# A change to a kernel

A Trainium2 kernel in raw Bass. Each change is traced through the code before it is run; then its result is given, and at the end why.

## The inputs

From the reference program:

~~~python
kernel_name = 'mk_macaron_d1_jaxref_r8_beb9ea'
_drawn_inputs = setup_inputs
def setup_inputs(seed: int=0):
    np.random.seed(seed)
    _w = jnp.asarray
    def _L0_attn_setup():
        import jax, jax.numpy as jnp
        import numpy as np
        D_MODEL = 128
        N_HEAD = 16
        HEAD_DIM = D_MODEL // N_HEAD
        EPS = 1e-06
        B, T = (4, 128)
        def _eml(x, agg, eps=EPS):
            return jnp.log(jnp.abs(x) + eps) - jnp.log(agg + eps)
        def _split_heads(t):
            b, s, _ = t.shape
            return t.reshape(b, s, N_HEAD, HEAD_DIM).transpose(0, 2, 1, 3)
        key = jax.random.key(seed)
        k0, k1, k2, k3 = jax.random.split(key, 4)
        x = jax.random.normal(k0, (B, T, D_MODEL), dtype=jnp.float32)
        bound = 0.1 / np.sqrt(D_MODEL)
        w_qkv = jax.random.uniform(k1, (3 * D_MODEL, D_MODEL), jnp.float32, -bound, bound)
        w_ky = jax.random.uniform(k2, (D_MODEL, D_MODEL), jnp.float32, -bound, bound)
        w_proj = jax.random.uniform(k3, (D_MODEL, D_MODEL), jnp.float32, -bound, bound)
        return {'x': x, 'w_qkv': w_qkv, 'w_ky': w_ky, 'w_proj': w_proj}
    _L0_attn_in = _L0_attn_setup()
    def _L0_ffn_setup():
        import jax, jax.numpy as jnp
        import numpy as np
        S, N, D, F, E = (256, 8, 128, 512, 8)
        STD = 0.02
        key = jax.random.key(seed)
        ks = jax.random.split(key, 5)
        x = jax.random.normal(ks[0], (S, N, D), dtype=jnp.float32)
        Wg = jax.random.normal(ks[1], (E, D), dtype=jnp.float32) * STD
        W1 = jax.random.normal(ks[2], (E, F, D), dtype=jnp.float32) * STD
        b1 = jnp.zeros((E, F), dtype=jnp.float32)
        W2 = jax.random.normal(ks[3], (E, D, F), dtype=jnp.float32) * STD
        b2 = jnp.zeros((E, D), dtype=jnp.float32)
        return {'x': x, 'Wg': Wg, 'W1': W1, 'b1': b1, 'W2': W2, 'b2': b2}
    _L0_ffn_in = _L0_ffn_setup()
    _d = {'L0_attn_x': _L0_attn_in['x'], 'L0_attn_w_qkv': _L0_attn_in['w_qkv'], 'L0_attn_w_ky': _L0_attn_in['w_ky'], 'L0_attn_w_proj': _L0_attn_in['w_proj'], 'L0_ffn_Wg': _L0_ffn_in['Wg'], 'L0_ffn_W1': _L0_ffn_in['W1'], 'L0_ffn_b1': _L0_ffn_in['b1'], 'L0_ffn_W2': _L0_ffn_in['W2'], 'L0_ffn_b2': _L0_ffn_in['b2']}
    _x0 = _d['L0_attn_x']
    _d['L0_attn_x'] = jax.random.normal(jax.random.fold_in(jax.random.key(seed), 1), (4, 512, 128), dtype=_x0.dtype)
    del _x0
    return _d
def setup_inputs(seed=0):
    import zlib
    import numpy as np
    out = dict(_drawn_inputs(seed))
    spreads = {'L0_ffn_b1': (0.0, 0.8), 'L0_ffn_b2': (0.0, 0.457)}
    factors = {'L0_attn_w_qkv': 8.0,
     'L0_attn_w_ky': 8.0,
     'L0_attn_w_proj': 8.0,
     'L0_ffn_Wg': 2.965,
     'L0_ffn_W1': 5.925,
     'L0_ffn_W2': 5.367}
    for name, (base, spread) in spreads.items():
        noise = np.random.default_rng([zlib.crc32(name.encode()), seed]).standard_normal(out[name].shape)
        drawn = base * np.exp(spread * noise) if base else spread * noise
        out[name] = jnp.asarray(drawn.astype(out[name].dtype))
    for name, factor in factors.items():
        out[name] = (out[name] * factor).astype(out[name].dtype)
    return out
~~~

## The kernel

This version passes the check below. Parts that the changes do not touch are left out, as marked.

~~~python
import numpy as np
import concourse.bass as bass
from concourse import mybir
from contextlib import ExitStack
P = 128
NT = 16
NB, TB = 4, 4
SEQ = TB * P
# ... lines 9 to 14 stand in the diff
NS = NT + E - 1
H, HD = 16, 8
HP = H // 2
TERMS = 3
Q_TERMS = (0, 0, 1, 1, 0, 2)
K_TERMS = (0, 1, 0, 1, 2, 0)
KROWS = HD * len(Q_TERMS)
EXP_AND_LN = 6
EPS = 1e-6
LN_EPS = 1e-5
SCALE = float(1.0 / np.sqrt(HD))
CLIP = 15.0 / SCALE
MASKED = -3.0e4
STEPS = NB * HP
# ... lines 29 to 34 left out
QUAD = 32
# ... lines 36 to 42 left out
GROUPS = -(-NS // 4)
# ... lines 44 to 54 left out
END_STEP = (NB - 1) * HP + X_AT + 2
LN_PARTS = ((0, 0, 2), (0, 2, 4), (1, 0, 2), (1, 2, 4), (2, 0, 3), (2, 3, 4))
LN_EARLY = (NB - 1) * HP + LAG - 1 + HP
TURN_EARLY = (NB - 1) * HP + N_AT + 1
# ... lines 59 to 65 left out
    return sum(leaving(u) is not None for u in range(v))
def build(nc, x_in, wattn_in, wg_in, w1_in, w2_in, b2_in, out):
    f32, bf16, u32, i32 = mybir.dt.float32, mybir.dt.bfloat16, mybir.dt.uint32, mybir.dt.int32
    ALU, ACT, AX = mybir.AluOpType, mybir.ActivationFunctionType, mybir.AxisListType.X
    ds = bass.ds
    ctx = ExitStack()
    with ctx:
        def sb(name, shape, dt=f32):
            return ctx.enter_context(nc.sbuf_tensor(name, shape, dt))
        def sem(name):
            return ctx.enter_context(nc.semaphore(name))
        X = sb("X", [P, NT, P])
        R1 = sb("R1", [P, 8192])
        W1 = R1[:, 0:RING * W1_W].rearrange("p (r n) -> p r n", r=RING)
        W2 = R1[:, RING * W1_W:RING * W1_W + E * F]
        XN2 = R1[:, 0:2048].rearrange("p (n d) -> p n d", n=NT)
# ... lines 82 to 88 left out
        OT = R1[:, 7488:8000]
        QREM = OT
        stats = R1[:, 8000:8096].rearrange("p (n s) -> p n s", n=NT)
        mv = R1[:, 8096:8128].rearrange("p (n s) -> p n s", n=NT)
        lnt = R1[:, 8128:8192].rearrange("p (k n) -> p k n", k=4)
        R2 = sb("R2", [P, 4608])
        R2W = R2[:, :].rearrange("p (r n) -> p r n", r=3)[:, 0:3:2, 0:HEAD_W]
        R2B = R2[:, :].bitcast(bf16).rearrange("p (r t n) -> p r t n", r=3, t=TERMS)
# ... lines 97 to 107 stand in the diff
        BL = R3[0:E, 12544:12672]
        BR = R3[0:E, 12672:12800]
        BT = R3[0:E, 13824:14016].bitcast(bf16).rearrange("p (t n) -> p t n", t=TERMS)
        XT = R3[:, 14784:15808].rearrange("p (r n) -> p r n", r=2)
        T3 = R3[:, 16384:24576]
        sh = T3[:, 0:128].rearrange("p (n e) -> p n e", n=NT)
        ex = T3[:, 128:256].rearrange("p (n e) -> p n e", n=NT)
        cand = T3[:, 256:384].rearrange("p (n e) -> p n e", n=NT)
        posm = T3[:, 384:512].rearrange("p (n e) -> p n e", n=NT)
        ntc = T3[:, 512:640].rearrange("p (e j) -> p e j", e=E)
        bsm = T3[:, 640:704].rearrange("p (e j) -> p e j", e=E)
# ... lines 119 to 131 stand in the diff
        VF = sb("V", [P, NT * H * (HD + 1) + QUAD])
        V = VF[:, 0:NT * H * (HD + 1)].rearrange("p (n h c) -> p n h c", n=NT, h=H)
        QPS = sb("QPS", [P, 2, HP, SEQ], bf16)
        QB = QPS[:, :, :, :].rearrange("p r q n -> p (r q n)")[:, 0:2 * TERMS * 2 * SEQ]\
            .rearrange("p (r t n) -> p r t n", r=2, t=TERMS)
        SP3 = (R2B[:, 0], R2B[:, 1], R2B[:, 2], QB[:, 0], QB[:, 1], R2B[:, 0])
        CL3 = sb("CL3", [P, 2, SEQ])
        CL = [R2[:, 1536 + a:1536 + a + 2 * n].rearrange("p (r n) -> p r n", r=2)
              for a, n in ((0, P), (2 * P, 2 * P), (6 * P, 3 * P))] + [CL3]
        WA = sb("WA", [P, 5, P])
        WG = sb("WG", [P, E])
        ident = sb("ident", [P, P])
        tri = sb("tri", [P, P])
        ones = sb("ones", [P, P])
        MA = sb("MA", [P, SEQ])
        MB = sb("MB", [P, 5 * P], i32)
        utri = sb("utri", [P, P], bf16)
        onesb = sb("onesb", [P, P], bf16)
        em8 = sb("em8", [P, E])
        erow = sb("erow", [P, E])
        j128 = sb("j128", [P, NT])
        lower8 = sb("lower8", [P, E, E])
        slot_no = sb("slot_no", [P, NS])
        seen = sb("seen", [P, TB])
# ... lines 156 to 166 stand in the diff
        s_wa = sem("attn_weights_loaded")
        s_w1 = [sem(f"w1_ring_{k}_loaded") for k in range(RING)]
        s_w2 = sem("w2_loaded")
        s_b = sem("biases_loaded")
        s_bt = sem("bias_terms_ready")
        s_bd = sem("bias_terms_stored")
        s_bs = sem("bias_rows_loaded")
        s_z = sem("zero_tile_ready")
# ... lines 175 to 177 left out
        s_c0 = sem("const_fill")
# ... lines 179 to 188 left out
        s_oh = sem("onehot_ready")
        s_rk = sem("ranks_ready")
        s_pos = sem("positions_ready")
        s_sct = sem("rows_scattered")
        s_xs = [[sem(f"slots_{r}_{g}_loaded") for g in range(GROUPS)] for r in range(2)]
        s_px = sem("slot_transposed")
        s_vx = sem("slot_t_copied")
        s_up = sem("up_done")
# ... lines 197 to 204 stand in the diff
        s_rem = sem("remainder_ready")
        s_lo = sem("terms_ready")
        s_mid = sem("second_term_ready")
        s_stk = [sem(f"stack_{i}_written") for i in range(6)]
        s_qv = sem("qv_done")
        s_qc = sem("q_copied")
        s_vc = sem("v_copied")
        s_pa = sem("ly_ready")
# ... lines 213 to 261 left out
        def half(w):
            return slice(w * 2 * SEQ, (w + 1) * 2 * SEQ)
        def spread(a, axis, n):
            shape = list(a.shape)
            shape[axis] = n
# ... lines 267 to 269 left out
        block = ctx.enter_context(nc.Block())
        def rows_of(terms, term):
            return [t for t in range(len(terms)) if terms[t] == term]
        def load_x(engine, r, slots):
            for s0 in range(slots[0], slots[-1] + 1, 4):
                group = range(s0, min(s0 + 4, slots[-1] + 1))
                rows = [engine.value_load(srow[0:1, s:s + 1], min_val=0, max_val=E * E_ROWS - P)
                        for s in group]
# ... lines 278 to 286 stand in the diff
                engine.dma_start(xs_d[ds(row, P), :], Z).then_inc(s_zd, 16)
        @block.sync
        def _(sp):
            for b in range(NB):
                sp.dma_start(X[:, b * TB:(b + 1) * TB, :],
                             x_in[b * SEQ:(b + 1) * SEQ, :].rearrange("(n p) d -> p n d", p=P))\
                    .then_inc(s_x[b], 16)
            sp.dma_start(WG[:, :], wg_in).then_inc(s_wg, 16)
            sp.dma_start(BL, b2_in).then_inc(s_b, 16)
            sp.dma_start(W2, w2_in).then_inc(s_w2, 16)
            sp.dma_start(WA[:, :, :], wattn_in).then_inc(s_wa, 16)
            def load_w1(r, s, k):
                e = sp.value_load(emap[0:1, ds(s, 1)], min_val=0, max_val=E - 1)
# ... lines 300 to 311 stand in the diff
                    sp.dma_start(bs_d.rearrange("t (e n) -> e t n", e=E), BT).then_inc(s_bd, 16)
                    sp.wait_ge(s_bd, 16)
                    sp.dma_start(BS, bs_d).then_inc(s_bs, 16)
# ... lines 315 to 326 stand in the diff
                    sp.wait_ge(s_xr, NT)
                dst = (QS, YS, KS)[which]
                for term, ready in enumerate((s_hi, s_mid, s_lo)):
                    sp.wait_ge(ready, 2 * (u + 1))
                    for t in rows_of(K_TERMS if which else Q_TERMS, term):
                        for par in range(2):
                            sp.dma_start(dst[stack_rows(par, t), :, half(w)],
                                         SP3[u][64 * par:64 * par + 64, term, :])\
                                .then_inc(s_stk[u], 16)
            sp.wait_ge(s_stk[3], STACK_DMAS)
            sp.wait_ge(s_stk[4], STACK_DMAS)
            for b in range(NB):
                if b >= 2:
                    sp.wait_ge(s_pb, 6 * HP * (b - 1))
                for term, ready in enumerate((s_qhi, s_qmid, s_qlo)):
                    sp.wait_ge(ready, b + 1)
                    for t in rows_of(Q_TERMS, term):
                        for par in range(2):
                            sp.dma_start(QPS[stack_rows(par, t), b % 2, :, :],
                                         QP3[64 * par:64 * par + 64, term, :]).then_inc(s_qps, 16)
            sp.wait_ge(s_pb, 6 * STEPS)
            sp.dma_start(BS, bs_d).then_inc(s_bs, 16)
            sp.wait_ge(s_pr, NB)
            sp.dma_start(W2, w2_in).then_inc(s_w2, 16)
            slots(1)
            for b in range(NB):
                sp.wait_ge(s_xr, NT + NB + TB * (b + 1))
                sp.dma_start(out[b * SEQ:(b + 1) * SEQ, :].rearrange("(n p) d -> p n d", p=P),
                             X[:, b * TB:(b + 1) * TB, :]).then_inc(s_out, 16)
# ... lines 356 to 362 stand in the diff
            pool.memset(utri[:, :], 1.0).then_inc(s_c0, 1)
            pool.memset(onesb[:, :], 1.0).then_inc(s_c0, 1)
            pool.memset(MA[:, :], CLIP).then_inc(s_c0, 1)
            pool.memset(MB[:, :], -1).then_inc(s_c0, 1)
            pool.memset(VF[:, :], 1.0).then_inc(s_c0, 1)
            ok = dict(allow_small_or_imprecise_dtypes=True)
            pool.iota(em8[:, :], [[1, E]], base=-E, channel_multiplier=0, **ok).then_inc(s_c0, 1)
            pool.iota(erow[:, :], [[E_ROWS, E]], base=0, channel_multiplier=0, **ok).then_inc(s_c0, 1)
            pool.iota(j128[:, :], [[P, NT]], base=0, channel_multiplier=0, **ok).then_inc(s_c0, 1)
# ... lines 372 to 379 stand in the diff
                               base=0, pattern=[[1, P]], channel_multiplier=-1).then_inc(s_c, 1)
            pool.affine_select(out=utri[:, :], in_=utri[:, :], compare_op=ALU.is_gt, fill=0.0,
                               base=0, pattern=[[1, P]], channel_multiplier=-1).then_inc(s_c, 1)
            pool.affine_select(out=MA[:, SEQ - P:SEQ], in_=MA[:, SEQ - P:SEQ], compare_op=ALU.is_ge,
                               fill=MASKED, base=0, pattern=[[-1, P]], channel_multiplier=1)\
                .then_inc(s_c, 1)
            for at in (0, P):
                pool.affine_select(out=MB[:, at:at + P], in_=MB[:, at:at + P], compare_op=ALU.is_ge,
                                   fill=0, base=0, pattern=[[1, P]], channel_multiplier=-1)\
# ... lines 389 to 409 stand in the diff
                    pool.wait_ge(s_mid, m + 1)
                    pool.tensor_tensor(SP3[u][:, 2, c * SEQ:(c + 1) * SEQ], REM[:, c, :],
                                       SP3[u][:, 1, c * SEQ:(c + 1) * SEQ], ALU.subtract)\
                        .then_inc(s_lo, 1)
            done = [0]
            def link(ins):
                done[0] += 1
                ins.then_inc(s_pool, 1)
                pool.wait_ge(s_pool, done[0])
            def agg_sums(b):
# ... lines 420 to 422 left out
                link(pool.tensor_scalar(by_pair[0], a, 2.0, 5 * EPS, ALU.mult, ALU.add))
                pool.tensor_scalar(by_pair[1], a, 3 * EPS, None, ALU.add).then_inc(s_apre, 1)
            def scale_q(b):
                t4 = rt[:, 1, :]
                pool.wait_ge(s_arec, b + 1)
                link(pool.tensor_scalar(t4, t4, SCALE, None, ALU.mult))
                for i in range(TB):
# ... lines 430 to 432 left out
                    pool.tensor_tensor(q, q, r, ALU.mult).then_inc(s_qsc, 1)
            def query_part(b):
                t0, t4, s_, u_, p_, den = (rt[:, j, :] for j in range(6))
                link(pool.tensor_scalar(s_, t0, EPS, None, ALU.mult))
                link(pool.tensor_tensor(u_, s_, s_, ALU.mult))
                link(pool.tensor_scalar(p_, u_, 1.0 / 9.0, 1.0 / 7.0, ALU.mult, ALU.add))
                for c in (1.0 / 5.0, 1.0 / 3.0, 1.0):
                    link(pool.tensor_tensor(p_, p_, u_, ALU.mult))
                    link(pool.tensor_scalar(p_, p_, c, None, ALU.add))
                link(pool.tensor_tensor(p_, p_, s_, ALU.mult))
                pool.tensor_scalar(ckf(b), p_, 2.0, None, ALU.mult).then_inc(s_ck, 1)
            def key_counts(b):
# ... lines 445 to 449 left out
                link(pool.tensor_tensor(den.rearrange("p (i h) -> p i h", i=TB), ck[:, b % 2, :, :],
                                        seen_h, ALU.mult))
                pool.tensor_scalar(den, den, EPS, None, ALU.add).then_inc(s_dpre, 1)
            def scaled_q_terms(b):
# ... lines 454 to 458 left out
                pool.tensor_tensor(QP3[:, 2, :], QREM, QP3[:, 1, :], ALU.subtract).then_inc(s_qlo, 1)
            def normalise(b):
# ... lines 461 to 464 left out
                link(pool.tensor_tensor(numf, numf, aof[:, :, 0:HD], ALU.add))
                pool.wait_ge(s_drec, b + 1)
                pool.tensor_tensor(numf, numf, spread(rt[:, 5, :].rearrange("p (n o) -> p n o", o=1),
                                                      2, HD), ALU.mult).then_inc(s_num, 1)
            for s in range(END_STEP):
                for b in range(NB):
# ... lines 471 to 473 left out
                    if at == R_AT:
                        scale_q(b)
                    if at == Q_AT:
                        scaled_q_terms(b)
                        query_part(b)
                    if at == V_AT:
                        key_counts(b)
# ... lines 481 to 489 stand in the diff
                act.add_instruction(mybir.InstLoadActFuncSet(
                    name=nc.get_next_instruction_name(), act_func_set_id=number,
                    engine=mybir.EngineType.Activation, ins=[], outs=[]))
            def deviations(part):
                _, b0, b1 = LN_PARTS[part]
                act.wait_ge(s_var, part + 1)
                act.activation(lnt[:, 1, b0 * TB:b1 * TB], lnt[:, 0, b0 * TB:b1 * TB], ACT.Sqrt)\
                    .then_inc(s_std, 1)
            def copy_xnt(k, b0, b1, xnt):
                for g in range(b0, b1):
                    act.wait_ge(s_tp, NB * k + g + 1)
                    act.activation(xnt[:, g * SEQ:(g + 1) * SEQ], PS[:, g % 2, :], ACT.Copy)\
                        .then_inc(s_xnt, 1)
            def gelu(r, s, k):
                act.wait_ge(s_up, s + (r * NS + 1))
                for c in range(FC):
                    if c == 0 and (not isinstance(s, int) or s >= 2):
                        act.wait_ge(s_dn, s + (r * NS - 1))
                    last = act.activation(HT[:, k % 2, c * P:(c + 1) * P],
                                          PS[:, k % 2, c * P:(c + 1) * P], ACT.Gelu,
                                          bias=W1[:, k, F + c:F + c + 1])
                last.then_inc(s_h, 1)
            def ffn(r):
# ... lines 513 to 519 stand in the diff
                    e = act.value_load(emap[0:1, k:k + 1], min_val=0, max_val=E - 1)
                    act.dma_start(W1[:, k, :], w1_in[ds(e, 1), :, :].rearrange("o p n -> p (o n)"))\
                        .then_inc(s_w1[k], 16)
                for k in range(RING):
                    gelu(r, k, k)
                with act.Fori(1, NS // RING) as g:
                    for k in range(RING):
                        gelu(r, g * RING + k, k)
                for s in range(NS // RING * RING, NS):
                    gelu(r, s, s % RING)
# ... lines 530 to 534 left out
            def first_term(m):
# ... lines 536 to 539 left out
                act.activation(SP3[u][:, 0, c * SEQ:(c + 1) * SEQ], PS[:, PJ_BANK[m // 6] + c, :],
                               ACT.Copy)\
                    .then_inc(s_hi, 1)
            def second_term(m):
                u, c = m // 2, m % 2
                act.wait_ge(s_rem, m + 1)
                act.activation(SP3[u][:, 1, c * SEQ:(c + 1) * SEQ], REM[:, c, :], ACT.Copy)\
# ... lines 547 to 564 left out
            def after(s):
# ... lines 566 to 571 left out
                for b in range(NB):
                    if s == b * HP + T_AT + late(b):
                        act.wait_ge(s_ot, b + 1)
                        act.wait_ge(s_qlo, min(b + 2, NB))
                        act.activation(OT, PS[:, 7, :], ACT.Copy).then_inc(s_otc, 1)
            def first_pass(s, tiles):
                for i in tiles:
                    n = (i + 1) * P
                    act.wait_ge(s_cl, 4 * s + (i + 1))
                    for par in range(2):
                        act.activation(CL[i][:, par, 0:n], CL[i][:, par, 0:n], ACT.Exp,
                                       scale=SCALE,
                                       accum_out=aggf[:, ds(s + (2 * i + par) * STEPS, 1)])\
# ... lines 585 to 616 left out
        def _(dve):
            done = [0]
            def mark(ins, times=1):
                done[0] += times
                ins.then_inc(s_dve, 1)
            def settle():
                dve.wait_ge(s_dve, done[0])
            def link(ins):
                mark(ins)
                settle()
# ... lines 627 to 632 left out
            def layer_norm(part, xn):
# ... lines 634 to 636 left out
                dve.tensor_scalar(var, mv[:, b0 * TB:b1 * TB, 1], LN_EPS, None, ALU.add)\
# ... lines 638 to 640 left out
                link(dve.tensor_tensor(tmp, inv, inv, ALU.mult))
                link(dve.tensor_tensor(tmp, tmp, var, ALU.mult))
                link(dve.tensor_scalar(tmp, tmp, -0.5, 1.5, ALU.mult, ALU.add))
                link(dve.tensor_tensor(inv, inv, tmp, ALU.mult))
                for n in range(b0 * TB, b1 * TB):
                    dve.tensor_scalar(xn[:, n, :], X[:, n, :], mv[:, n, 0:1], lnt[:, 2, n:n + 1],
                                      ALU.subtract, ALU.mult).then_inc(s_xn, 1)
            def over_n(a, k=NT):
                return spread(a.rearrange("p (o e) -> p o e", o=1), 1, k)
            def over_e(a, k=E):
                return spread(a.rearrange("p (n o) -> p n o", o=1), 2, k)
            def route(r, i):
                n0, n1 = ROUTE_TILES[r][i]
                n, part = n1 - n0, 2 * r + i + 1
                oh_, sh_, cand_, posm_ = (a[:, n0:n1, :] for a in (oh, sh, cand, posm))
                mx_, cmin_, posf_ = (a[:, n0:n1] for a in (mx, cmin, posf))
                def of_part(bank):
                    return PS[:, bank + i, n0 * E:n1 * E].rearrange("p (n e) -> p n e", n=n)
                if i == 0:
                    link(dve.memset(oh[:, NT, :], 0.0))
                dve.wait_ge(s_sc, part)
                link(dve.reduce_max(mx_, of_part(2), axis=AX))
                dve.tensor_tensor(sh_, of_part(2), over_e(mx_), ALU.subtract).then_inc(s_sh, 1)
                dve.wait_ge(s_sh, part)
                dve.wait_ge(s_c, 7)
                link(dve.scalar_tensor_tensor(out=cand_, in0=sh_, scalar=0.0, in1=over_n(em8[:, :], n),
                                              op0=ALU.is_ge, op1=ALU.mult))
                link(dve.tensor_reduce(cmin_, cand_, axis=AX, op=ALU.min))
                dve.tensor_tensor(oh_, over_n(em8[:, :], n), over_e(cmin_), ALU.is_equal)\
                    .then_inc(s_oh, 1)
                dve.wait_ge(s_rk, part)
                link(dve.tensor_tensor(posm_, of_part(4), over_n(erow[:, :], n), ALU.add))
                link(dve.tensor_tensor(posm_, posm_, oh_, ALU.mult))
                link(dve.reduce_sum(posf_, posm_, axis=AX))
                dve.tensor_copy(posx[:, n0:n1], posf_).then_inc(s_row, 1)
            def slot_map(r):
                link(dve.tensor_copy(cnt, PS[:, 5, NT * E:NT * E + E]))
                dve.tensor_tensor(zrow, cnt, erow[:, :], ALU.add).then_inc(s_cnt, 1)
                link(dve.tensor_tensor(ntc, over_e(cnt, NT), over_n(j128[:, :], E), ALU.is_gt))
                link(dve.reduce_sum(nt, ntc, axis=AX))
                link(dve.tensor_tensor(bsm, over_n(nt, E), lower8[:, :, :], ALU.mult))
                link(dve.reduce_sum(bst, bsm, axis=AX))
                link(dve.tensor_tensor(bend, bst, nt, ALU.add))
# ... lines 684 to 712 stand in the diff
            def constants():
                dve.wait_ge(s_b, 16)
                link(dve.tensor_copy(BT[:, 0, :], BL))
                link(dve.tensor_tensor(BR, BL, BT[:, 0, :], ALU.subtract))
                link(dve.tensor_copy(BT[:, 1, :], BR))
                link(dve.tensor_tensor(BR, BR, BT[:, 1, :], ALU.subtract))
                dve.tensor_copy(BT[:, 2, :], BR).then_inc(s_bt, 1)
                dve.wait_ge(s_c, 7)
                link(dve.tensor_scalar(MB[:, :], MB[:, :], 1, None, ALU.logical_shift_right))
            def ffn(r):
                route(r, 1)
# ... lines 724 to 739 stand in the diff
                                             op0=ALU.mult, op1=ALU.add).then_inc(s_xr, 1)
                if r == 0:
                    dve.wait_ge(s_xr, TB * (b + 1))
                    moments(b)
            for part in range(2):
                for b in (2 * part, 2 * part + 1):
                    dve.wait_ge(s_x[b], 16)
                    moments(b)
                layer_norm(part, XN1)
            route(0, 0)
            ffn(0)
            def remainder(m):
# ... lines 752 to 755 left out
                dve.tensor_tensor(REM[:, c, :], PS[:, PJ_BANK[m // 6] + c, :], SP3[u][:, 0, c * SEQ:(c + 1) * SEQ],
                                  ALU.subtract).then_inc(s_rem, 1)
# ... lines 758 to 775 left out
            def clip_scores(s, i, first):
# ... lines 777 to 781 left out
                dve.scalar_tensor_tensor(
                    out=CL[i][:, :, 0:n], in0=PS[:, bank:bank + 2, 0:n], scalar=-CLIP,
                    in1=spread(MA[:, SEQ - n:SEQ].rearrange("p (o n) -> p o n", o=1), 1, 2),
                    op0=ALU.max, op1=ALU.min).then_inc(s_cl, 1)
            def abs_scores(v, k, alone):
# ... lines 787 to 793 left out
                elif v == TAIL + 3 and k == 0:
                    dve.wait_ge(s_e, 2 * TB * STEPS)
                    dve.wait_ge(s_qt, NB)
# ... lines 797 to 799 left out
                dve.tensor_tensor(
                    head_weights(v, par)[:, at:at + n].bitcast(i32), PS[:, bank, 0:n].bitcast(i32),
# ... lines 802 to 811 left out
            def v_prefix(b):
# ... lines 813 to 816 left out
                dve.tensor_tensor(NUM.rearrange("p i h c -> p (i h) c"),
                                  PS[:, 7, :].rearrange("p (h c) -> p h c", c=HD),
                                  over_e(ckf(b), HD), ALU.mult).then_inc(s_vp, 1)
            def scaled_q_terms(b):
# ... lines 821 to 825 left out
                dve.tensor_tensor(QREM, PS[:, 7, :], QP3[:, 0, :], ALU.subtract).then_inc(s_qrem, 1)
            def after(s):
# ... lines 828 to 831 left out
                for b in range(NB):
# ... lines 833 to 840 left out
                    if at == N_AT + late(b):
# ... lines 842 to 844 left out
                        link(dve.tensor_tensor(den, den, AO.rearrange("p i h c -> p (i h) c")[:, :, HD],
                                               ALU.add))
                        dve.reciprocal(den, den).then_inc(s_drec, 1)
                    if at == X_AT + late(b):
                        dve.wait_ge(s_pr, b + 1)
                        xb = X[:, b * TB:(b + 1) * TB, :]
                        dve.tensor_tensor(xb, PS[:, 7, :].rearrange("p (n d) -> p n d", n=TB), xb,
                                          ALU.add).then_inc(s_xr, 1)
                        dve.wait_ge(s_xr, NT + b + 1)
                        moments(b)
            dve.wait_ge(s_stk[1], STACK_DMAS)
            for s in range(END_STEP):
# ... lines 857 to 867 left out
                if s == LN_EARLY:
                    layer_norm(4, XN1)
            layer_norm(5, XN1)
            route(1, 0)
            ffn(1)
            for b in range(NB):
                residual(1, b)
        @block.tensor
        def _(pe):
            def layer_norm(part, xn):
                k, b0, b1 = LN_PARTS[part]
                for g in range(b0, b1):
                    pe.wait_ge(s_xn, NT * k + TB * (g + 1))
                    if g >= 2:
                        pe.wait_ge(s_xnt, NB * k + g - 1)
# ... lines 883 to 886 left out
            def gate(r, i, n0, n1):
                for n in range(n0, n1):
                    if n % TB == 0:
                        pe.wait_ge(s_xnt, 2 * NB * r + n // TB + 1)
                    last = pe.matmul(PS[:, 2 + i, n * E:(n + 1) * E], XNT1[:, n * P:(n + 1) * P],
# ... lines 892 to 894 left out
            def ranks(r, i):
# ... lines 896 to 898 left out
                pe.matmul(PS[:, 4 + i, n0 * E:end * E], utri[:, :], oh[:, n0:end, :],
                          start=True, stop=False)
                for n in range(end - 1):
                    first = max(n + 1, n0)
                    last = pe.matmul(PS[:, 4 + i, first * E:end * E], onesb[:, :],
                                     spread(oh[:, n:n + 1, :], 1, end - first), start=False,
                                     stop=n == end - 2)
                last.then_inc(s_rk, 1)
            def slot_transposes(r, g):
                pe.wait_ge(s_xs[r][g], 16 * min(4, NS - 4 * g))
                if g >= 2:
                    pe.wait_ge(s_vx, r * GROUPS + g - 1)
                for s in range(4 * g, min(4 * g + 4, NS)):
                    last = pe.transpose(PS[:, 4 + g % 2, (s % 4) * P:(s % 4 + 1) * P], XS[:, s, :],
                                        ident[:, :])
                last.then_inc(s_px, 1)
            def up(r, s):
                if s % 4 == 0:
                    pe.wait_ge(s_vx, r * GROUPS + s // 4 + 1)
                if s >= 2:
                    pe.wait_ge(s_h, r * NS + s - 1)
                pe.wait_ge(s_w1[s % RING], 16 * (r * ring_uses(s % RING) + s // RING + 1))
                for c in range(FC):
                    last = pe.matmul(PS[:, s % 2, c * P:(c + 1) * P],
                                     W1[:, s % RING, c * P:(c + 1) * P],
# ... lines 924 to 926 left out
            def down(r, s):
                e = pe.value_load(emap[0:1, s:s + 1], min_val=0, max_val=E - 1)
                if s == 0:
                    pe.wait_ge(s_bs, 16 * (r + 1))
                pe.wait_ge(s_h, r * NS + s + 1)
                if s >= 2:
                    pe.wait_ge(s_y, r * NS + s - 1)
                pe.matmul(PS[:, 6 + s % 2, 0:P], onesb[0:TERMS, :], BS[:, ds(e * P, P)],
                          start=True, stop=False)
                for c in range(FC):
                    last = pe.matmul(PS[:, 6 + s % 2, 0:P], HT[:, s % 2, c * P:(c + 1) * P],
                                     W2[:, ds(e * F + c * P, P)], start=False, stop=c == FC - 1)
                last.then_inc(s_dn, 1)
            def ring_uses(k):
                return len(range(k, NS, RING))
# ... lines 942 to 948 stand in the diff
                        up(r, s)
                        if s % 4 == 1 and s // 4 + 1 < GROUPS:
                            slot_transposes(r, s // 4 + 1)
                    if s == 1:
                        pe.wait_ge(s_w2, 16 * (r + 1))
                    if s >= 1:
                        down(r, s - 1)
            pe.wait_ge(s_c, 7)
            pe.wait_ge(s_wg, 16)
            layer_norm(0, XN1)
            gate(0, 0, *ROUTE_TILES[0][0])
            layer_norm(1, XN1)
            ranks(0, 0)
            ffn(0)
            def project(m):
# ... lines 964 to 967 left out
                at = w * 2 * SEQ + (m % 2) * SEQ
                pe.matmul(PS[:, PJ_BANK[m // 6] + m % 2, :], WA[:, WCOL[which], :], XNT2[:, at:at + SEQ],
# ... lines 970 to 981 left out
            pe.wait_ge(s_xnt, NB + 2)
# ... lines 983 to 989 left out
            pe.wait_ge(s_xnt, 2 * NB)
            def scores_a(s, i):
# ... lines 992 to 995 left out
                for par in range(2):
                    rows = slice(64 * par, 64 * par + KROWS)
                    last = pe.matmul(PS[:, 2 * (i % 2) + par, 0:n],
                                     QS[rows, hp, (b * TB + i) * P:(b * TB + i + 1) * P],
                                     YS[rows, hp, b * SEQ:b * SEQ + n], start=True, stop=True)
                last.then_inc(s_pa, 1)
            def scores_b(v, k, alone):
# ... lines 1003 to 1018 left out
                for j in SEG_J[g]:
                    n = SEQ - j * P
                    last = pe.matmul(PS[:, b_bank(k, alone), at:at + n],
                                     KS[rows, hp, (b * TB + j) * P:(b * TB + j + 1) * P],
                                     QPS[rows, b % 2, hp, j * P:SEQ], start=True, stop=True)
                    at += n
                last.then_inc(s_pb, 1)
            def weigh(v, piece):
# ... lines 1027 to 1034 left out
                for u in (v, v + 1):
                    for par in range(2):
                        quad = QUAD * (2 * par + u % 2)
                        head = ((b * TB + j) * H + par * HP + u % HP) * (HD + 1)
                        last = pe.matmul(PS[quad:quad + QUAD, av_bank(v), j * P:SEQ],
                                         VF[:, head:head + QUAD],
                                         head_weights(u, par)[:, J_OFF[j]:J_OFF[j] + SEQ - j * P],
                                         start=piece == 0, stop=piece == TB - 1)
                last.then_inc(s_av, 1)
            def weighed_t(v, step):
# ... lines 1045 to 1048 left out
                used = ident[:, :].rearrange("p (q r) -> p q r", r=QUAD)[:, :, 0:HD + 1]
                for i in range(TB):
                    at = AO_COL + i * 4 * (HD + 1)
                    last = pe.matmul(PS[:, b_bank(AO_K, step >= TAIL), at:at + 4 * (HD + 1)], AOT[:, i * P:(i + 1) * P],
                                     used, start=True, stop=True)
                last.then_inc(s_aotp, 1)
            def v_prefix(b, shift):
                if shift == 0:
                    if b + 1 < NB:
                        pe.wait_ge(s_qrem, b + 2)
                    if b:
                        pe.wait_ge(s_xr, NT + b)
                last = pe.matmul(PS[:, 7, shift * P:SEQ], (ones if shift else tri)[:, :],
                                 V[:, b * TB:(b + 1) * TB - shift, :, 0:HD], start=shift == 0,
                                 stop=shift == TB - 1)
                if shift == TB - 1:
                    last.then_inc(s_cv, 1)
            def after(s):
# ... lines 1067 to 1070 left out
                if s == 6:
                    pe.wait_ge(s_rem, 12)
                    pe.wait_ge(s_qc, NT // 2)
                    pe.wait_ge(s_vc, NT)
                for b in range(NB):
                    at = s - b * HP
                    if at == Q_AT:
                        pe.wait_ge(s_qsc, TB * (b + 1))
                        if b >= 2:
                            pe.wait_ge(s_xr, NT + b - 1)
# ... lines 1081 to 1098 left out
            for s in range(END_STEP):
# ... lines 1100 to 1123 left out
                if s == TURN_EARLY:
# ... lines 1125 to 1127 left out
                    layer_norm(4, XN1)
# ... lines 1129 to 1133 left out
            layer_norm(5, XN1)
            ranks(1, 0)
            ffn(1)
def kernel(L0_attn_x, L0_attn_w_qkv, L0_attn_w_ky, L0_attn_w_proj, L0_ffn_Wg, L0_ffn_W1, L0_ffn_b1,
# ... lines 1138 to 1142 left out
    wq, wk, wv = np.split(np.asarray(L0_attn_w_qkv), 3, axis=0)
# ... lines 1144 to 1149 left out
    arrays = {
        "x": c(np.asarray(L0_attn_x).reshape(NT * P, P)),
        "wattn": c(wattn),
        "wg": c(np.asarray(L0_ffn_Wg).T),
        "w1": c(np.concatenate([np.transpose(np.asarray(L0_ffn_W1), (0, 2, 1)),
                                np.transpose(np.asarray(L0_ffn_b1).reshape(E, FC, P), (0, 2, 1))], 2)),
        "w2": c(np.transpose(np.asarray(L0_ffn_W2).reshape(E, P, FC, P), (3, 0, 2, 1)).reshape(P, E * F)),
# ... lines 1157 to 1159 left out
    args = [nc.dram_tensor(n, a.shape, mybir.dt.from_np(a.dtype), kind="ExternalInput").ap()
            for n, a in arrays.items()]
    out = nc.dram_tensor("out", (NT * P, P), mybir.dt.float32, kind="ExternalOutput").ap()
    build(nc, *args, out)
    r = run_bass_kernel_spmd(nc, [arrays], core_ids=[0])
    return r.results[0]["out"].reshape(NB, SEQ, P)
~~~

## The check

Each version is built for the chip and then run in the instruction-level simulator with its race detector on. The run must end, and the outputs must be finite and agree with the reference within bounds. A version can fail by a data race, a semaphore race, a deadlock, NaN or inf, wrong values, a read of memory that it has not written, or a refusal by the build. The simulator fills memory that was never written with NaN and refuses most reads of bytes that still belong to an earlier tile.

## Change 1, to the kernel above

~~~diff
--- before.py
+++ after.py
@@ -9,6 +9,7 @@
 E, F = 8, 512
 FC = F // P
 W1_W = F + FC
+ROW = P + 1
 RING = 4
 E_ROWS = NT * P + P
 SP_SLOTS = 8
@@ -97,11 +98,13 @@
         R3 = sb("R3", [P, 24576])
         stacks = R3[:, :].bitcast(bf16).rearrange("p (s q n) -> p s q n", s=3, q=HP)
         QS, YS, KS = stacks[:, 0], stacks[:, 1], stacks[:, 2]
-        XS = R3[:, 0:NS * P].rearrange("p (s d) -> p s d", s=NS)
-        YO = R3[:, 2944:2944 + NS * P].rearrange("p (s d) -> p s d", s=NS)
-        XN1 = R3[:, 5888:7936].rearrange("p (n d) -> p n d", n=NT)
+        XS_ROWS = R3[:, 0:NS * ROW].rearrange("p (s d) -> p s d", s=NS)
+        XS = XS_ROWS[:, :, 0:P]
+        YO = R3[:, 2968:2968 + NS * P].rearrange("p (s d) -> p s d", s=NS)
+        XN1_ROWS = R3[:, 5912:5912 + NT * ROW].rearrange("p (n d) -> p n d", n=NT)
+        XN1 = XN1_ROWS[:, :, 0:P]
         XNT1 = R3[:, 10496:12544]
-        Z = R3[:, 15808:15936]
+        Z = R3[:, 15808:15808 + ROW]
         YG = R3[:, 20480:22528].rearrange("p (n d) -> p n d", n=NT)
         HT = R3[:, 8960:9984].rearrange("p (r n) -> p r n", r=2)
         BS = R3[0:TERMS, 9984:10496].bitcast(bf16)
@@ -119,13 +122,13 @@
         mapm = T3[:, 704:704 + NS * E].rearrange("p (s e) -> p s e", s=NS)
         rt = sb("rt", [P, 6, TB * H])
         mx, cmin, ssum, posf = (T3[:, 896 + 16 * k:912 + 16 * k] for k in range(4))
-        cnt, nt, bst, brow, bend = (T3[:, 960 + 8 * k:968 + 8 * k] for k in range(5))
+        cnt, nt, bst, bend = (T3[:, 960 + 8 * k:968 + 8 * k] for k in range(4))
         mapf = T3[:, 1000:1000 + NS]
         oh = T3[:, 1024:1092].bitcast(bf16).rearrange("p (n e) -> p n e", n=NT + 1)
         posx = T3[:, 1100:1116].bitcast(u32)
         zrow = T3[:, 1120:1128].bitcast(u32)
         srow = T3[:, 1130:1130 + NS].bitcast(u32)
-        shift, hole = T3[:, 1160:1168], T3[:, 1168:1176]
+        ends, hole = T3[:, 1160:1168], T3[:, 1168:1176]
         holes, rowf, used = (T3[:, 1180 + 30 * k:1180 + 30 * k + NS] for k in range(3))
         holem = T3[:, 1270:1270 + NS * E].rearrange("p (s e) -> p s e", s=NS)
         QT = sb("QT", [P, NT, P])
@@ -156,11 +159,12 @@
         agg = sb("agg", [P, TB, 2, STEPS])
         ck = sb("ck", [P, 2, TB, H])
         coef = sb("coef", [P, NT])
-        posi = sb("posi", [P, NT], u32)
+        spare = sb("spare", [P, NS])
+        dest = sb("dest", [P, NS], u32)
         emap = sb("emap", [P, NS], u32)
         PS = ctx.enter_context(nc.psum_tensor("PS", [P, 8, 512], f32))
-        xs_d = nc.dram_tensor("xs_d", (E * E_ROWS, P), f32, kind="Internal").ap()
-        ys_d = nc.dram_tensor("ys_d", (NS * P, P), f32, kind="Internal").ap()
+        xs_d = nc.dram_tensor("xs_d", (E * E_ROWS, ROW), f32, kind="Internal").ap()
+        y_d = nc.dram_tensor("y_d", (NT * P + NS * P, P), f32, kind="Internal").ap()
         bs_d = nc.dram_tensor("bias_terms_d", (TERMS, E * P), bf16, kind="Internal").ap()
         s_x = [sem(f"x_{b}_loaded") for b in range(NB)]
         s_wg = sem("gate_weights_loaded")
@@ -197,8 +201,9 @@
         s_h = sem("gelu_done")
         s_dn = sem("down_done")
         s_y = sem("y_copied")
-        s_yd = sem("y_stored")
-        s_yg = [sem(f"y_{b}_gathered") for b in range(NB)]
+        s_dest = sem("destinations_ready")
+        s_yd = sem("y_scattered_back")
+        s_yg = [sem(f"y_{b}_loaded") for b in range(NB)]
         s_xr = sem("residual_ready")
         s_pj = sem("projection_done")
         s_hi = sem("first_term_ready")
@@ -278,9 +283,9 @@
                 engine.wait_ge(s_sct, 16 * NT * (r + 1))
                 engine.wait_ge(s_zd, 16 * E * (r + 1))
                 for s, row in zip(group, rows):
-                    engine.dma_start(XS[:, s, :], xs_d[ds(row, P), :]).then_inc(s_xs[r][s // 4], 16)
+                    engine.dma_start(XS_ROWS[:, s, :], xs_d[ds(row, P), :]).then_inc(s_xs[r][s // 4], 16)
         def pad(engine, r, experts):
-            engine.wait_ge(s_z, r + 1)
+            engine.wait_ge(s_z, 3 * (r + 1))
             engine.wait_ge(s_cnt, r + 1)
             for e in experts:
                 row = engine.value_load(zrow[0:1, e:e + 1], min_val=0, max_val=E * E_ROWS - P)
@@ -300,12 +305,9 @@
                 sp.wait_ge(s_h, s + (r * NS - RING + 1))
                 sp.dma_start(W1[:, k, :], w1_in[ds(e, 1), :, :].rearrange("o p n -> p (o n)"))\
                     .then_inc(s_w1[k], 16)
-            def store_y(r, s):
-                sp.wait_ge(s_y, s + (r * NS + 1))
-                sp.dma_start(ys_d[ds(s * P, P), :], YO[:, ds(s, 1), :]).then_inc(s_yd, 16)
             def slots(r):
                 pad(sp, r, range(0, E // 2))
-                sp.wait_ge(s_pos, 2 * r + 1)
+                sp.wait_ge(s_pos, r + 1)
                 load_x(sp, r, range(0, SP_SLOTS))
                 if r == 0:
                     sp.wait_ge(s_bt, 1)
@@ -315,12 +317,14 @@
                 with sp.Fori(0, NS // RING - 1) as g:
                     for k in range(RING):
                         load_w1(r, g * RING + (RING + k), k)
-                        store_y(r, g * RING + k)
                 done = (NS // RING - 1) * RING
                 for k in range(NS % RING):
                     load_w1(r, done + RING + k, k)
-                for s in range(done, NS):
-                    store_y(r, s)
+                sp.wait_ge(s_yd, 16 * NS * (r + 1))
+                for b in range(NB):
+                    sp.dma_start(YG[:, b * TB:(b + 1) * TB, :],
+                                 y_d[b * SEQ:(b + 1) * SEQ, :].rearrange("(n p) d -> p n d", p=P))\
+                        .then_inc(s_yg[b], 16)
             slots(0)
             for u, (which, w) in enumerate(UNITS):
                 if u == 2:
@@ -356,7 +360,12 @@
             sp.wait_ge(s_out, 16 * NB)
         @block.gpsimd
         def _(pool):
-            pool.memset(Z, 0.0).then_inc(s_z, 1)
+            def token_numbers():
+                pool.memset(Z[:, 0:P], 0.0).then_inc(s_z, 1)
+                pool.memset(Z[:, P:ROW], float(2 * (NT + NS) * P)).then_inc(s_z, 1)
+                pool.iota(XN1_ROWS[:, :, P], [[P, NT]], base=0, channel_multiplier=1,
+                          allow_small_or_imprecise_dtypes=True).then_inc(s_z, 1)
+            token_numbers()
             pool.memset(ident[:, :], 0.0).then_inc(s_c0, 1)
             pool.memset(tri[:, :], 1.0).then_inc(s_c0, 1)
             pool.memset(ones[:, :], 1.0).then_inc(s_c0, 1)
@@ -372,8 +381,10 @@
             pool.iota(lower8[:, :, :], [[1, E], [-1, E]], base=0, channel_multiplier=0, **ok)\
                 .then_inc(s_c0, 1)
             pool.iota(slot_no[:, :], [[1, NS]], base=0, channel_multiplier=0, **ok).then_inc(s_c0, 1)
+            pool.iota(spare[:, :], [[P, NS]], base=NT * P, channel_multiplier=1, **ok)\
+                .then_inc(s_c0, 1)
             pool.iota(seen[:, :], [[P, TB]], base=1, channel_multiplier=1, **ok).then_inc(s_c0, 1)
-            pool.wait_ge(s_c0, 14)
+            pool.wait_ge(s_c0, 15)
             pool.affine_select(out=ident[:, :], in_=ident[:, :], compare_op=ALU.not_equal, fill=1.0,
                                base=0, pattern=[[-1, P]], channel_multiplier=1).then_inc(s_c, 1)
             pool.affine_select(out=tri[:, :], in_=tri[:, :], compare_op=ALU.is_ge, fill=0.0,
@@ -389,21 +400,23 @@
                     .then_inc(s_c, 1)
             pool.tensor_scalar(lower8[:, :, :], lower8[:, :, :], 0.0, None, ALU.is_gt).then_inc(s_c, 1)
             def scatter(r):
+                pool.wait_ge(s_z, 3 * (r + 1))
                 for i, (n0, n1) in enumerate(ROUTE_TILES[r]):
                     pool.wait_ge(s_row, 2 * r + i + 1)
                     for n in range(n0, n1):
                         pool.indirect_dma_start(xs_d, bass.IndirectOffsetOnAxis(posx[:, n:n + 1], 0),
-                                                XN1[:, n, :], None).then_inc(s_sct, 16)
-                pool.wait_ge(s_pos, 2 * r + 1)
+                                                XN1_ROWS[:, n, :], None).then_inc(s_sct, 16)
+                pool.wait_ge(s_pos, r + 1)
                 load_x(pool, r, range(SP_SLOTS, NS))
-            def gather(r):
-                pool.wait_ge(s_yd, 16 * NS * (r + 1))
-                for n in range(NT):
-                    pool.indirect_dma_start(YG[:, n, :], None, ys_d,
-                                            bass.IndirectOffsetOnAxis(posi[:, n:n + 1], 0))\
-                        .then_inc(s_yg[n // TB], 16)
+            def scatter_back(r):
+                for s in range(NS):
+                    if s % 4 == 0:
+                        pool.wait_ge(s_dest, r * GROUPS + s // 4 + 1)
+                    pool.wait_ge(s_y, r * NS + s + 1)
+                    pool.indirect_dma_start(y_d, bass.IndirectOffsetOnAxis(dest[:, s:s + 1], 0),
+                                            YO[:, s, :], None).then_inc(s_yd, 16)
             scatter(0)
-            gather(0)
+            scatter_back(0)
             for u in range(len(UNITS)):
                 for c in range(2):
                     m = 2 * u + c
@@ -481,9 +494,9 @@
                     if at == N_AT + late(b):
                         normalise(b)
             pool.wait_ge(s_pa, TB * STEPS)
-            pool.memset(Z, 0.0).then_inc(s_z, 1)
+            token_numbers()
             scatter(1)
-            gather(1)
+            scatter_back(1)
         @block.scalar
         def _(act):
             def tables(number):
@@ -513,7 +526,7 @@
                 act.wait_ge(s_sh, 2 * r + 2)
                 act.activation(ex, sh, ACT.Exp).then_inc(s_ex, 1)
                 pad(act, r, range(E // 2, E))
-                act.wait_ge(s_pos, 2 * r + 1)
+                act.wait_ge(s_pos, r + 1)
                 if r:
                     act.wait_ge(s_pr, NB)
                 for k in range(RING):
@@ -684,29 +697,29 @@
                 link(dve.tensor_tensor(mapm, over_e(slot_no[:, :]), over_n(bend, NS), ALU.is_ge))
                 link(dve.reduce_sum(mapf, mapm, axis=AX))
                 link(dve.tensor_scalar(mapf, mapf, float(E - 1), None, ALU.min))
+                link(dve.tensor_tensor(ends, cnt, erow[:, :], ALU.add))
                 link(dve.tensor_scalar(hole, nt, float(-P), float(E_ROWS), ALU.mult, ALU.add))
                 link(dve.tensor_tensor(holem, mapm, over_n(hole, NS), ALU.mult))
                 link(dve.reduce_sum(holes, holem, axis=AX))
                 link(dve.scalar_tensor_tensor(out=rowf, in0=slot_no[:, :], scalar=float(P), in1=holes,
                                               op0=ALU.mult, op1=ALU.add))
                 link(dve.tensor_scalar(used, mapm[:, :, E - 1], -1.0, 1.0, ALU.mult, ALU.add))
-                link(dve.tensor_tensor(rowf, rowf, used, ALU.mult))
+                link(dve.scalar_tensor_tensor(out=rowf, in0=rowf, scalar=ends[:, E - 1:E], in1=used,
+                                              op0=ALU.subtract, op1=ALU.mult))
+                link(dve.tensor_scalar(rowf, rowf, ends[:, E - 1:E], None, ALU.add))
                 link(dve.tensor_copy(srow, rowf))
                 dve.tensor_copy(emap[:, :], mapf).then_inc(s_pos, 1)
-                link(dve.tensor_scalar(brow, bst, float(P), None, ALU.mult))
-                link(dve.tensor_tensor(shift, brow, erow[:, :], ALU.subtract))
-                link(dve.tensor_tensor(posm, oh[:, 0:NT, :], over_n(shift), ALU.mult))
-                link(dve.reduce_sum(mx, posm, axis=AX))
-                link(dve.tensor_tensor(posf, posf, mx, ALU.add))
-                dve.tensor_copy(posi[:, :], posf).then_inc(s_pos, 1)
                 dve.wait_ge(s_ex, r + 1)
                 link(dve.reduce_sum(ssum, ex, axis=AX))
                 link(dve.reciprocal(ssum, ssum))
                 link(dve.tensor_scalar(coef[:, :], ssum, 0.5, None, ALU.mult))
-            def copy_xt(r, g, w):
+            def copy_xt(r, g, slots):
+                w = slots * P
                 dve.wait_ge(s_px, g + (r * GROUPS + 1))
                 dve.tensor_copy(XT[:, ds(g & 1, 1), 0:w], PS[:, ds((g & 1) + 4, 1), 0:w])\
                     .then_inc(s_vx, 1)
+                dve.tensor_tensor(dest[:, ds(g * 4, slots)], XS_ROWS[:, ds(g * 4, slots), P],
+                                  spare[:, ds(g * 4, slots)], ALU.min).then_inc(s_dest, 1)
             def slot_out(r, s):
                 dve.wait_ge(s_dn, s + (r * NS + 1))
                 dve.tensor_copy(YO[:, ds(s, 1), :], PS[:, ds((s & 1) + 6, 1), 0:P]).then_inc(s_y, 1)
@@ -724,16 +737,16 @@
                 slot_map(r)
                 if r == 0:
                     constants()
-                copy_xt(r, 0, SEQ)
+                copy_xt(r, 0, 4)
                 with dve.Fori(0, GROUPS - 2) as g:
-                    copy_xt(r, g + 1, SEQ)
+                    copy_xt(r, g + 1, 4)
                     for k in range(4):
                         slot_out(r, g * 4 + k)
-                copy_xt(r, GROUPS - 1, (NS - 4 * (GROUPS - 1)) * P)
+                copy_xt(r, GROUPS - 1, NS - 4 * (GROUPS - 1))
                 for s in range(4 * (GROUPS - 2), NS):
                     slot_out(r, s)
             def residual(r, b):
-                dve.wait_ge(s_yg[b], 16 * TB * (r + 1))
+                dve.wait_ge(s_yg[b], 16 * (r + 1))
                 for n in range(b * TB, (b + 1) * TB):
                     dve.scalar_tensor_tensor(out=X[:, n, :], in0=YG[:, n, :],
                                              scalar=coef[:, n:n + 1], in1=X[:, n, :],
@@ -942,7 +955,7 @@
             def ffn(r):
                 gate(r, 1, *ROUTE_TILES[r][1])
                 ranks(r, 1)
-                pe.wait_ge(s_pos, 2 * r + 2)
+                pe.wait_ge(s_pos, r + 1)
                 slot_transposes(r, 0)
                 for s in range(NS + 1):
                     if s < NS:
~~~

### Trace

1. The hunks, in order.
 - `ROW = P + 1` is 129.
 - `XS_ROWS`, `XN1_ROWS` and `Z` widen to 129; `YO` moves to 2968.
 - `brow` goes, `bend` moves to 984, `shift` becomes `ends`.
 - `posi` goes; `spare` and `dest` come.
 - `xs_d` rows widen; `ys_d` becomes `y_d` with 4992 rows.
 - `s_dest` is new.
 - Pads wait `s_z` at 3 per round; `s_pos` counts 1 per round.
 - SP's `store_y` goes; SP now loads `YG` after `s_yd`.
 - Pool: `token_numbers`, the `spare` iota (15 on `s_c0`), `scatter_back` instead of `gather`.
 - DVE: `slot_map` sends unused slots to `ends`; `copy_xt` computes `dest`; `residual` waits 16 per round.
 - PE waits `s_pos` at r + 1.

2. Do the R3 views still fit? NS = 16 + 8 - 1 = 23. `XS_ROWS` takes 0 to 2967, `YO` 2968 to 5912, `XN1_ROWS` 5912 to 7976. `HT` begins at 8960. `Z` takes 15808 to 15937, after `XT` ends at 15808 and before `T3` at 16384. In `T3`, `bend` is 984 to 992 and `mapf` starts at 1000. No overlap.

3. Space: the growth is 92 + 92 - 64 = 120 bytes. The printed tensors per partition: X 8192, R1 32768, R2 18432, R3 98304, rt 1536, QT 8192, V 9344, QPS 16384, CL3 4096, WA 2560, WG 32, three squares 1536, MA 2048, MB 2560, two bf16 squares 512, small constants 492, agg 1024, ck 512, coef 64, `spare`, `dest` and `emap` 276. That makes 208864. The limit is about 212,800, so about 3,900 bytes remain. Lines 82 to 88 are left out; they stand among views of R1.

4. Constants: before, 8 memsets and 6 iotas reached 14. `spare` makes 15, matching `pool.wait_ge(s_c0, 15)`. Every `s_c` increment follows that wait, and DVE passes `dve.wait_ge(s_c, 7)` in `route`, so `spare` is written before `copy_xt` reads it.

5. Is the token column ordered with its scatter? `token_numbers` gives `s_z` 3 increments; `scatter` waits `3 * (r + 1)`, and both pads do too. Its iota writes column P only, while DVE writes `XN1[:, n, :]`, columns 0 to 127, so nothing is shared although the two are unordered in time. The value 128n + p matches the `"(n p) d -> p n d"` layout. `Z` has both parts set: zeros, and 2 * 39 * 128 = 9984.

6. Round 1 rewrites `Z` and the column after `pool.wait_ge(s_pa, TB * STEPS)`. `XN1_ROWS` lies in QS (0 to 8192) and `Z` in YS (8192 to 16384), both read by `scores_a`, which increments `s_pa` after its matmuls. Round 0's DMAs out of them ended before Pool's `s_sct` and `s_zd` waits in `load_x`. DVE's early layer norm touches the same head pairs as before, 5 to 7, since 5912 / 1024 and 7975 / 1024 stay within them.

7. Rows of `xs_d`: a used slot starts at the expert's base plus a multiple of 128. With cnt = 130 it has two slots, rows 0 to 255; tokens fill 0 to 129 and the pad 130 to 257. Every row is written. An unused slot formerly read row 0, which holds live tokens; would it now scatter a token twice? (rowf - ends) * 0 + ends gives `ends[7]`, exactly where the pad of expert 7 starts, so all 128 tags are 9984. Its largest value is 15232 + 2048 = 17280, equal to the `value_load` maximum E * E_ROWS - P = 17408 - 128. The numbers are exact in fp32. The scalar pointer `ends[:, E - 1:E]` is a [P, 1] fp32 operand, as the Trainium skill's VectorE page permits. `cnt` and `erow` are still intact when `ends` is formed.

8. `dest`: min(tag, 2048 + 128s + p). A token keeps its number below 2048; a pad goes to a private row up to 2048 + 22 * 128 + 127 = 4991, the last of 4992 rows. The DMA page warns that indices repeated in one scatter keep a single writer; here all rows of all slots are distinct. The sum of loads 0 to 2047 is covered because each token sits in one slot.

9. Who orders DVE's read of `XS_ROWS[:, ..., P]`? `slot_transposes` waits `s_xs[r][g]` for the full group count, then raises `s_px`; `copy_xt` waits `s_px`. Group 0: slots 0 to 3, `s_dest` 1. The loop runs g = 0 to 3, giving groups 1 to 4. The last has 23 - 20 = 3 slots, `ds(20, 3)`, `s_dest` 6. Both inputs start at partition 0, and the u32 output holds integers.

10. `scatter_back`: slot 0 waits `s_dest` 1 and `s_y` 1; slot 4 waits 2 and 5; slot 20 waits 6 and 21; slot 22 waits `s_y` 23. In round 1, slot 0 waits 7 and 24. The producer yields group g + 1 before `slot_out` of group g, and nothing in DVE waits on Pool there, so no cycle arises.

11. SP loses the `s_y` waits with `store_y`. What covers the later stack writes over `XS`, `YO` and the tags? `sp.wait_ge(s_yd, 16 * NS * (r + 1))` needs all 23 scatters complete, each behind `s_dest` and `s_y`. The skill's rule that only the full increment means landed data is met: 368, then 736. `YG` is then loaded by four DMAs, 16 on each `s_yg[b]`; `residual` waits 16, then 32. Round 1's `YG` load comes after `sp.wait_ge(s_pb, 6 * STEPS)`, so KS is read out. W1 loads in SP's loop wait `s_h` only, which PE and ACT reach without SP's later waits.

12. Reuse in round 1: `YO`, `dest` and `y_d` are rewritten after DVE passed `s_yg`, hence after SP passed `s_yd`. SP's `y_d` loads of round 0 are complete at the same point.

13. `s_pos` r + 1: PE's first transposes overwrite banks 4 and 5. DVE's reads of those banks, `posm_` and `cnt`, are linked before `emap` raises `s_pos`. The dropped second increment guarded only `posi`, which no reader uses now. `emap` and `srow` are complete at that increment.

14. Weighing: the riskiest new access is SP's plain read of `y_d`, closed by the `s_yd` wait for 16 * NS, followed by the dead slots, closed by the `ends` blend. The token column written beside DVE's rows shares no byte with them. No fault was found, so the forecast is a pass; the residue of doubt lies in the unprinted lines and in strided neighbours under the race detector.

Verdict before the run: it passes the check (chance of passing: 86 in 100).

### Result

The version passed the check.

## Why change 1 passed

A near version failed with a data race:

~~~text
RaceCondition: Single-core race (core 0)
WRITE(y_d) without proper synchronization with prior op WRITE(y_d) that updates y_scattered_back to 32, but this WRITE only waited on y_scattered_back >= 0. Both are SDMA packets (numbered per (queue, engine) ring, over the whole run, in the order their producers registered them): prior is packet #32 on SWDGE queue 0 (qPoolDynamic) engine 9; current is packet #34 on SWDGE queue 0 (qPoolDynamic) engine 12: different SDMA engines of one queue, and nothing but a waited semaphore orders packets across engines. Remedy: wait the earlier DMA's semaphore before issuing the later one, or keep every pac [cut]
[cut]
~~~

From that version to this one (the hunks that bear on the fault; 2 others are left out):

~~~diff
--- before.py
+++ after.py
@@ -101,13 +101,9 @@
         XS_ROWS = R3[:, 0:NS * ROW].rearrange("p (s d) -> p s d", s=NS)
         XS = XS_ROWS[:, :, 0:P]
-        XS_TOKEN = R3[:, 0:NS * ROW].bitcast(u32).rearrange("p (s d) -> p s d", s=NS)[:, :, P:ROW]
         YO = R3[:, 2968:2968 + NS * P].rearrange("p (s d) -> p s d", s=NS)
         XN1_ROWS = R3[:, 5912:5912 + NT * ROW].rearrange("p (n d) -> p n d", n=NT)
         XN1 = XN1_ROWS[:, :, 0:P]
-        XN1_TOKEN = R3[:, 5912:5912 + NT * ROW].bitcast(i32).rearrange(
-            "p (n d) -> p n d", n=NT)[:, :, P:ROW]
         XNT1 = R3[:, 10496:12544]
         Z = R3[:, 15808:15808 + ROW]
-        Z_TOKEN = R3[:, 15808 + P:15808 + ROW].bitcast(i32)
         YG = R3[:, 20480:22528].rearrange("p (n d) -> p n d", n=NT)
         HT = R3[:, 8960:9984].rearrange("p (r n) -> p r n", r=2)
@@ -164,8 +160,10 @@
         ck = sb("ck", [P, 2, TB, H])
         coef = sb("coef", [P, NT])
+        spare = sb("spare", [P, NS])
+        dest = sb("dest", [P, NS], u32)
         emap = sb("emap", [P, NS], u32)
         PS = ctx.enter_context(nc.psum_tensor("PS", [P, 8, 512], f32))
         xs_d = nc.dram_tensor("xs_d", (E * E_ROWS, ROW), f32, kind="Internal").ap()
-        y_d = nc.dram_tensor("y_d", (NT * P + P, P), f32, kind="Internal").ap()
+        y_d = nc.dram_tensor("y_d", (NT * P + NS * P, P), f32, kind="Internal").ap()
         bs_d = nc.dram_tensor("bias_terms_d", (TERMS, E * P), bf16, kind="Internal").ap()
         s_x = [sem(f"x_{b}_loaded") for b in range(NB)]
@@ -364,6 +363,7 @@
             def token_numbers():
                 pool.memset(Z[:, 0:P], 0.0).then_inc(s_z, 1)
-                pool.iota(Z_TOKEN, [[0, 1]], base=NT * P, channel_multiplier=1).then_inc(s_z, 1)
-                pool.iota(XN1_TOKEN, [[P, NT]], base=0, channel_multiplier=1).then_inc(s_z, 1)
+                pool.memset(Z[:, P:ROW], float(2 * (NT + NS) * P)).then_inc(s_z, 1)
+                pool.iota(XN1_ROWS[:, :, P], [[P, NT]], base=0, channel_multiplier=1,
+                          allow_small_or_imprecise_dtypes=True).then_inc(s_z, 1)
             token_numbers()
             pool.memset(ident[:, :], 0.0).then_inc(s_c0, 1)
@@ -382,6 +382,8 @@
                 .then_inc(s_c0, 1)
             pool.iota(slot_no[:, :], [[1, NS]], base=0, channel_multiplier=0, **ok).then_inc(s_c0, 1)
+            pool.iota(spare[:, :], [[P, NS]], base=NT * P, channel_multiplier=1, **ok)\
+                .then_inc(s_c0, 1)
             pool.iota(seen[:, :], [[P, TB]], base=1, channel_multiplier=1, **ok).then_inc(s_c0, 1)
-            pool.wait_ge(s_c0, 14)
+            pool.wait_ge(s_c0, 15)
             pool.affine_select(out=ident[:, :], in_=ident[:, :], compare_op=ALU.not_equal, fill=1.0,
                                base=0, pattern=[[-1, P]], channel_multiplier=1).then_inc(s_c, 1)
@@ -410,7 +412,7 @@
                 for s in range(NS):
                     if s % 4 == 0:
-                        pool.wait_ge(s_xs[r][s // 4], 16 * min(4, NS - s))
+                        pool.wait_ge(s_dest, r * GROUPS + s // 4 + 1)
                     pool.wait_ge(s_y, r * NS + s + 1)
-                    pool.indirect_dma_start(y_d, bass.IndirectOffsetOnAxis(XS_TOKEN[:, s, :], 0),
+                    pool.indirect_dma_start(y_d, bass.IndirectOffsetOnAxis(dest[:, s:s + 1], 0),
                                             YO[:, s, :], None).then_inc(s_yd, 16)
             scatter(0)
@@ -712,8 +714,11 @@
                 link(dve.reciprocal(ssum, ssum))
                 link(dve.tensor_scalar(coef[:, :], ssum, 0.5, None, ALU.mult))
-            def copy_xt(r, g, w):
+            def copy_xt(r, g, slots):
+                w = slots * P
                 dve.wait_ge(s_px, g + (r * GROUPS + 1))
                 dve.tensor_copy(XT[:, ds(g & 1, 1), 0:w], PS[:, ds((g & 1) + 4, 1), 0:w])\
                     .then_inc(s_vx, 1)
+                dve.tensor_tensor(dest[:, ds(g * 4, slots)], XS_ROWS[:, ds(g * 4, slots), P],
+                                  spare[:, ds(g * 4, slots)], ALU.min).then_inc(s_dest, 1)
             def slot_out(r, s):
                 dve.wait_ge(s_dn, s + (r * NS + 1))
~~~

The easiest place to break is the set of `y_d` writes. Pool issues 23 scatters per round and waits on `s_y` and `s_dest`, never on `s_yd`, between them. The DMA page says two DMAs on one queue are not ordered, so the scatters must not share a row.

The line that keeps them apart is the `ALU.min` of the tag column with `spare`. A pad row carries 2 * 39 * 128 = 9984, so it takes its slot's own row 2048 + 128s + p, at most 4991 of 4992. A token number is below 2048 and wins the minimum, and each token sits in one slot. SP reads rows 0 to 2047 only after `s_yd` reaches `16 * NS * (r + 1)`.

The near version tagged pads 2048 + p through `Z_TOKEN` and gave `y_d` only `NT * P + P` rows, so pads of different slots shared 128 dump rows. Its message is WRITE against WRITE on `y_d`: the prior one updates `y_scattered_back` to 32, the current one waited only for 0. The prior is likely slot 1's scatter, since each adds 16; the later slot is not named. The deciding rule, that only a waited semaphore orders packets across engines, is in the message and agrees with the DMA page.

On a chip. No chip run of this version is shown, and a pass in the simulator leaves that open.

The trace in hindsight. The forecast was right. Step 8 decided it: "all rows of all slots are distinct" is exactly what the near version lacked, though the repeat rule it cites concerns one DMA and the near fault lies between DMAs. Step 14 calls the plain read of `y_d` the riskiest access; the near run shows a write pair among the scatters, which step 8 had closed. Recounted: 4991 of 4992 rows, 208864 bytes with about 3,900 left, `s_yd` 368 and 736, `s_dest` 6, `ends[7]` at most 17280. Step 3 noted left-out lines 82 to 88. The pass settles step 14's doubt about strided neighbours under the race detector, for the simulator only.

To carry over. When several indirect scatters into one DRAM tensor are in flight with no wait between them, check that their row sets are disjoint across all of them, padding rows included, and not merely unique within each scatter.
